# A change to a kernel

A Trainium2 kernel in raw Bass. Each change is traced through the code before it is run; then its result is given, and at the end why.

## The inputs

The reference program's inputs, by name, type and shape:

~~~text
x: float32 [6250, 128]
src: int32 [106250]
dst: int32 [106250]
edge_attr_20: float32 [106250, 20]
edge_weight: float32 [106250]
L0_gnn_W: float32 [128, 128]
L0_gnn_b: float32 [128]
L0_gnn_gamma: float32 [128]
L0_gnn_beta: float32 [128]
L1_gnn_W_in2f: float32 [128, 128]
L1_gnn_W_f1: float32 [128, 20]
L1_gnn_b_f1: float32 [128]
L1_gnn_W_f2: float32 [128, 128]
L1_gnn_b_f2: float32 [128]
L1_gnn_W_o1: float32 [128, 128]
L1_gnn_b_o1: float32 [128]
L1_gnn_W_o2: float32 [128, 128]
L1_gnn_b_o2: float32 [128]
L2_gnn_theta_w: float32 [4, 128, 128]
L2_gnn_theta_b: float32 [4, 128]
L2_gnn_phi_w: float32 [4, 128, 128]
L2_gnn_phi_b: float32 [4, 128]
L3_gnn_W1: float32 [128, 128]
L3_gnn_b1: float32 [128]
L3_gnn_W2: float32 [128, 128]
L3_gnn_b2: float32 [128]
~~~

## The kernel

This version passes the check below. Parts that the changes do not touch are left out, as marked.

~~~python
import concourse.bass as bass
from concourse import mybir
from contextlib import ExitStack
P = 128
N = 6250
E = 106250
F = 128
K_ATTR = 20
NT = -(-N // P)
N_PAD = NT * P
GROUP = 7
SIZES = [6] * 7 + [5, 2]
STARTS = [sum(SIZES[:g]) for g in range(len(SIZES))]
NG = len(SIZES)
GN = GROUP * P
UNROLL = 32
HALF = 16
T = -(-E // (P * UNROLL)) * UNROLL
ITERS = T // UNROLL
# ... lines 20 to 26 stand in the diff
TB = -(-T // P)
BLOCK = 32
BLOCKS = T // BLOCK
BIG = 1.0e38
EPS = 1e-5
ALPHA = 0.01
SMU_S = 2.0 ** 0.5 * 2.5 * (1 - ALPHA)
SMU_G = (1 - ALPHA) / SMU_S
ROW_SUM = E_PAD
ROW_MAX = E_PAD + 1
# ... lines 37 to 42 stand in the diff
def gnn_kernel(nc, x, src, dst, edge_attr, edge_weight, w0, b0, gamma, beta, w_in2f, w_f1, b_f1,
               w_f2, b_f2, w_o1, b_o1, w_o2, b_o2, theta_w, theta_b, phi_w, phi_b, w1, b1, w2, b2, out):
    f32, i32, u32, bf16 = mybir.dt.float32, mybir.dt.int32, mybir.dt.uint32, mybir.dt.bfloat16
    ALU = mybir.AluOpType
    ACT = mybir.ActivationFunctionType
    ds = bass.ds
    ctx = ExitStack()
    with ctx:
        def sb(name, shape, dt=f32):
            return ctx.enter_context(nc.sbuf_tensor(name, shape, dt))
# ... lines 53 to 55 left out
        def sem(name, phase=True):
            s = ctx.enter_context(nc.semaphore(name))
            if phase:
                cleared.append(s)
            return s
        def wait(eng, s, value):
            if not isinstance(value, int) or value > 0:
                eng.wait_ge(s, value)
        def hold(eng, s, value):
            if not isinstance(value, int) or value > 0:
                eng.wait_ge(s, value)
                if not isinstance(value, int):
                    eng.sem_inc(held[eng.engine], 1)
        table = dram("table", (N_PAD, F))
# ... lines 70 to 79 left out
        BASE = sb("BASE", [P, NT, F])
# ... lines 81 to 84 left out
        SRCF = sb("SRCF", [P, T])
        SCAT = sb("SCAT", [P, T])
        ident = sb("ident", [P, P])
        ones = sb("ones", [P, P])
        ones_bf = sb("ones_bf", [2, P], bf16)
        lower = sb("lower", [P, P])
        iota_p = sb("iota_p", [P, 1])
        iota_bf = sb("iota_bf", [P, P], bf16)
        iota_i = sb("iota_i", [P, P], i32)
        iota_pi = sb("iota_pi", [P, 1], i32)
        zeros = sb("zeros", [P, HALF * F])
# ... lines 96 to 102 stand in the diff
            v = WORK[:, k * (T + 8):k * (T + 8) + T + 1]
            return v if dt == f32 else v.bitcast(dt)
        SRC, DP, LOI, HII = (field(k, i32) for k in range(4))
        SRC_LO, SRC_HI, DSTF = (field(k) for k in range(4, 7))
        LOB, HIB = field(7, bf16), field(8, bf16)
        deg = sb("deg", [P, NT])
        last_pad = sb("last_pad", [P, NT + 1])
        dinv = sb("dinv", [P, NT])
        tmpn = sb("tmpn", [P, 8, NT])
        idx_sum = sb("idx_sum", [P, NT], i32)
        idx_max = sb("idx_max", [P, NT], i32)
        idx_first = sb("idx_first", [P, NT], i32)
        seg = sb("seg", [P, 4])
        idx_patch = sb("idx_patch", [P, 1], i32)
        first_dst = sb("first_dst", [P, 1], i32)
        cont_cols = sb("cont_cols", [P, 2, P])
        CONT = sb("CONT", [P, P])
        CHAIN = sb("CHAIN", [P, P])
# ... lines 121 to 128 stand in the diff
        FE = sb("FE", [P, 2, GROUP, F])
        FT = sb("FT", [P, 2, GN])
        raw = NR[:, :, :, :].rearrange("p a b f -> p (a b) f")
        stats = sb("stats", [P, 2 * NG, 6])
        mv = sb("mv", [P, 2, GROUP, 2])
        norm = sb("norm", [P, 2, 3, GROUP])
        bnp = sb("bnp", [P, 8])
        WT = sb("WT", [P, 2, F])
        WO1 = sb("WO1", [P, F])
        WO2G = sb("WO2G", [P, F])
# ... lines 139 to 141 left out
        WE = sb("WE", [P, LAYERS, 2 * F])
# ... lines 143 to 153 left out
        AT = sb("AT", [P, 2, CQ, KA])
# ... lines 155 to 160 left out
        SROW = sb("SROW", [2, 2, HALF * P], bf16)
        banks = [ctx.enter_context(nc.psum_tensor(f"bank{i}", [P, 1024], f32)) for i in range(4)]
        def gsl(g, first=0, n=None):
            a = STARTS[g] + first
            return slice(a, a + (SIZES[g] if n is None else n))
        def group_rows(ap, g):
            return ap[gsl(g).start * P:gsl(g).stop * P, :].rearrange("(t p) f -> p t f", p=P)
        def bank(i, n=1):
            return banks[i // 2][:, i % 2 * 512:(i % 2 + n) * 512]
        loads_s, loads_a, consts = sem("loads_s"), sem("loads_a"), sem("consts")
        order_v, order_p, order_a = sem("order_v"), sem("order_p"), sem("order_a")
        pe_done, cp_done = sem("pe_done"), sem("cp_done")
        blocks_ready, blocks_out = sem("blocks_ready"), sem("blocks_out")
        hot, counted = sem("hot"), sem("counted")
# ... lines 175 to 181 stand in the diff
        attr_in = [sem(f"attr_in{i}") for i in range(2)]
        acc_in = [sem(f"acc_in{i}") for i in range(2)]
        spread, compared = sem("spread"), sem("compared")
        attr_turned, attr_sb = sem("attr_turned"), sem("attr_sb")
        hidden, gelu_done, filtered = sem("hidden"), sem("gelu_done"), sem("filtered")
        expanded, messaged = sem("expanded"), sem("messaged")
        summed, totalled = sem("summed"), sem("totalled")
        held = {e.engine: sem(f"held_{n}") for n, e in (("sp", nc.sync), ("pool", nc.gpsimd))}
        based, bn_ready, bn_root, bn_done = sem("based"), sem("bn_ready"), sem("bn_root"), sem("bn_done")
        rows_used, var_ready, std_ready = sem("rows_used"), sem("var_ready"), sem("std_ready")
        norm_ready, feat_ready = sem("norm_ready"), sem("feat_ready")
        turned, turned_sb = sem("turned"), sem("turned_sb")
# ... lines 194 to 200 stand in the diff
        x_in = sem("x_in", phase=False)
        added = [sem(f"added{k}", phase=False) for k in range(ACCS)]
        class Total:
            gathers = 0
            rows = [0, 0]
            patches = 0
        total = Total()
        def clear():
            with nc.Block() as block:
                @block.sync
# ... lines 211 to 221 left out
        class Steps:
# ... lines 223 to 227 left out
            def join(self):
                wait(self.eng, self.s, self.n)
            def then(self, ins):
                self.did(ins)
                self.join()
        with nc.Block() as block:
            @block.gpsimd
            def _(pool):
# ... lines 236 to 241 left out
                st.did(pool.iota(iota_pi[:], [[1, 1]], base=0, channel_multiplier=1))
                st.did(pool.iota(iota_i[:], [[1, P]], base=0, channel_multiplier=0))
                st.join()
                pool.affine_select(out=ident[:], in_=ones[:], compare_op=ALU.is_equal, fill=0.0,
                                   base=0, pattern=[[-1, P]], channel_multiplier=1)
                pool.affine_select(out=lower[:], in_=ones[:], compare_op=ALU.is_ge, fill=0.0,
                                   base=0, pattern=[[-1, P]], channel_multiplier=1)
                pool.affine_select(out=upper[:], in_=ones[:], compare_op=ALU.is_ge, fill=0.0,
                                   base=0, pattern=[[1, P]], channel_multiplier=-1)
            @block.vector
            def _(dve):
# ... lines 253 to 256 left out
                dve.memset(ones_bf[:], 1.0)
# ... lines 258 to 300 left out
        with nc.Block() as block:
            @block.tensor
            def _(pe):
                for k in range(NW):
                    wait(pe, cp_done, k - 3)
                    nc.tensor.transpose(bank(k % 4)[:, 0:F], raw[:, k, :], ident[:]).then_inc(pe_done, 1)
# ... lines 307 to 309 left out
                for l in range(LAYERS):
                    for k, first in ((4 + l, True), (4 + LAYERS + l, False)):
                        m = nc.tensor.matmul(bank(5)[:, l * F:(l + 1) * F], ones[0:1, :], rowb[:, k, :],
                                             start=first, stop=not first)
                m.then_inc(pe_done, 1)
                pe.wait_ge(order_p, 1)
                pe.wait_ge(cp_done, NW)
                for j in range(QUAD):
                    nc.tensor.transpose(bank(j)[0:KA, 0:F], WB[:, j, :], ident[:])
# ... lines 319 to 322 left out
                m.then_inc(pe_done, 1)
            @block.scalar
            def _(act):
                for k in range(NW):
                    act.wait_ge(pe_done, k + 1)
                    p = bank(k % 4)[:, 0:F]
                    if k < 2:
                        last = act.copy(WT[:, k, :], p)
                    elif k in (2, 4):
                        g, lin = (WF2G, WF2L) if k == 2 else (WO2G, WO2L)
                        act.activation(g[:], p, ACT.Copy, scale=SMU_G)
                        last = act.activation(lin[:], p, ACT.Copy, scale=ALPHA)
                    elif k == 3:
                        last = act.copy(WO1[:], p)
                    else:
                        which, l = divmod(k - 5, LAYERS)
                        last = act.copy(WE[:, l, 0:F] if which == 0 else BASE[:, l, :], p)
                    last.then_inc(cp_done, 1)
                act.wait_ge(pe_done, NW + 1)
                act.copy(bias_o2[:], bank(4)[:, 0:F])
                act.copy(bias_g[:, :, :].rearrange("p a b -> p (a b)"), bank(4)[:, F:3 * F])
                act.copy(bias_e[:, :, :].rearrange("p a b -> p (a b)"), bank(5))
                act.wait_ge(pe_done, NW + 2)
                for j in range(QUAD):
                    act.copy(W1Q[:, j, :], bank(j)[0:KA, 0:F])
                    act.copy(W21Q[:, j, :], bank(4 + j)[0:KA, 0:F] if j > 1 else bank(j)[0:KA, F:2 * F])
                act.activation(cols[:, 5:6], cols[:, 4:5], ACT.Copy, scale=SMU_S)
            @block.gpsimd
            def _(pool):
# ... lines 352 to 356 left out
                pool.affine_select(out=G[:, 0, :], in_=ones[:], compare_op=ALU.is_equal, fill=0.0,
                                   base=1, pattern=[[-1, P]], channel_multiplier=1)
                pool.affine_select(out=G[:, 1, :], in_=ones[:], compare_op=ALU.is_ge, fill=0.0,
                                   base=1 - P, pattern=[[-1, P]], channel_multiplier=1)
            @block.vector
            def _(dve):
# ... lines 363 to 366 left out
                st.did(dve.tensor_copy(SRCF[:], SRC[:, 0:T]))
# ... lines 368 to 385 left out
                st.did(dve.tensor_tensor(SRC_HI[:, 0:T], SRCF[:], SRC_LO[:, 0:T], ALU.subtract))
# ... lines 387 to 394 left out
        OL = WORK[:, 0:BLOCKS * P // 2].bitcast(bf16)
        ohl = OL.rearrange("p (t n) -> p t n", t=BLOCKS)
        OH = WORK[:, BLOCKS * P // 2:BLOCKS * (P + NT + 1) // 2].bitcast(bf16)
        ohh = OH.rearrange("p (t n) -> p t n", t=BLOCKS)[:, :, 0:NT]
        first_free = BLOCKS * (P + NT + 1) // 2
        SRC_T = WORK[:, first_free:first_free + TB * P].bitcast(bf16)
        assert first_free + TB * P <= 4 * (T + 8)
        srct = SRC_T[:, 0:2 * TB * P].rearrange("t (k b p) -> t k b p", k=2, b=TB)
        BLK = NR[:, :, :, :].rearrange("p a b f -> p (a b f)")[:, 0:NT * BLOCK]\
# ... lines 404 to 407 left out
        def table_row(ap, column):
            return bass.IndirectOffsetOnAxis(column.bitcast(u32), 0)
        def node_stats(dve, st, g):
# ... lines 411 to 414 left out
            wait(dve, feat_ready, g - 1)
# ... lines 416 to 419 left out
        def node_scale(dve, st, g):
            s, n = g % 2, SIZES[g]
            dve.wait_ge(std_ready, g + 1)
            st.then(dve.reciprocal(norm[:, s, 1, 0:n], norm[:, s, 0, 0:n]))
            dve.scalar_tensor_tensor(norm[:, s, 2, 0:n], mv[:, s, 0:n, 0], -1.0, norm[:, s, 1, 0:n],
                                     ALU.mult, ALU.mult).then_inc(norm_ready, 1)
        def node_norm(act, g):
# ... lines 427 to 430 left out
            wait(act, turned, g - 1)
            for t in range(n):
                i = act.activation(FE[:, s, t, :], X[:, STARTS[g] + t, :], ACT.Relu,
                                   bias=norm[:, s, 2, t:t + 1], scale=norm[:, s, 1, t:t + 1])
            i.then_inc(feat_ready, 1)
        def turn_features(pe, g, b, source=None):
            for t in range(SIZES[g]):
                m = nc.tensor.transpose(bank(b + t // 4)[:, t % 4 * P:(t % 4 + 1) * P],
                                        FE[:, g % 2, t, :] if source is None else source(t), ident[:])
            return m
        def copy_turned(act, g, b):
            act.wait_ge(turned, g + 1)
            wait(act, projected, g - 1)
# ... lines 444 to 446 left out
        def store_table(sp):
            for g in range(NG):
                sp.wait_ge(table_ready, g + 1)
                sp.dma_start(group_rows(table, g), TBL[:, gsl(g), :]).then_inc(table_out, 16)
        with nc.Block() as block:
            @block.vector
            def _(dve):
                st = Steps(dve, order_v)
                le, tile, upto, last, first, has, root, node = (tmpn[:, k, :] for k in range(8))
# ... lines 456 to 469 left out
                dve.wait_ge(pe_done, 1)
# ... lines 471 to 505 left out
                dve.wait_ge(pe_done, 2)
                st.then(dve.tensor_copy(first, bank(7)[:, 0:NT]))
                dve.tensor_tensor(deg[:], last_pad[:, 1:NT + 1], first, ALU.subtract).then_inc(cp_done, 1)
# ... lines 509 to 522 left out
                st.then(dve.tensor_single_scalar(last, last_pad[:, 1:NT + 1], -1.0, ALU.add))
                for o, row in ((idx_sum, ROW_SUM), (idx_max, ROW_MAX)):
                    st.then(dve.tensor_single_scalar(le, last, -float(row), ALU.add))
                    st.then(dve.tensor_tensor(le, le, has, ALU.mult))
                    st.then(dve.tensor_single_scalar(le, le, float(row), ALU.add))
                    st.then(dve.tensor_copy(o[:], le))
                st.then(dve.tensor_single_scalar(node, node, float(E_PAD), ALU.add))
                st.then(dve.tensor_tensor(le, first, node, ALU.subtract))
                st.then(dve.tensor_tensor(le, le, has, ALU.mult))
                st.then(dve.tensor_tensor(le, le, node, ALU.add))
# ... lines 533 to 538 left out
            def _(pe):
                def first_product(g):
                    pe.wait_ge(feat_ready, g + 1)
                    wait(pe, turned_sb, g)
                    turn_features(pe, g, 2).then_inc(turned, 1)
                    pe.wait_ge(turned_sb, g + 1)
                    wait(pe, evicted, g)
# ... lines 546 to 557 left out
                nc.tensor.matmul(bank(6)[:, 0:P], cont_cols[:, 0, :], ident[:], start=True, stop=True)
                nc.tensor.matmul(bank(6)[:, P:2 * P], cont_cols[:, 1, :], ident[:], start=True,
                                 stop=True).then_inc(pe_done, 1)
                first_product(0)
                for k in range(2 * TB):
                    which, b = divmod(k, TB)
                    w = min(P, T - b * P)
                    wait(pe, src_sb, k)
                    nc.tensor.transpose(bank(1)[0:w, 0:P], (SRC_HI, SRC_LO)[which][:, b * P:b * P + w],
                                        ident[:]).then_inc(src_turned, 1)
# ... lines 568 to 570 left out
                nc.tensor.matmul(bank(7)[:, 0:NT], G[:, 0, :], last_pad[:, 1:NT + 1], start=True, stop=False)
                nc.tensor.matmul(bank(7)[:, 0:NT], G[:, 1, :], last_pad[:, 0:NT], start=False,
                                 stop=True).then_inc(pe_done, 1)
                for g in range(NG):
                    pe.wait_ge(ht_scaled, g + 1)
                    wait(pe, table_ready, g - 1)
# ... lines 577 to 580 left out
            def _(act):
# ... lines 582 to 587 left out
                for g in range(NG):
# ... lines 589 to 594 left out
                    for k in range(2 * TB):
# ... lines 596 to 598 left out
                        act.copy(srct[0:w, which, b, :], bank(1)[0:w, 0:P]).then_inc(src_sb, 1)
# ... lines 600 to 603 left out
                for g in range(NG):
                    h = HT[:, STARTS[g] * P:(STARTS[g] + SIZES[g]) * P]
                    act.activation(h, h, ACT.Identity, bias=bnp[:, 6:7], scale=bnp[:, 4:5])\
# ... lines 607 to 610 left out
            def _(pool):
                pool.wait_ge(blocks_ready, 1)
                pool.wait_ge(blocks_out, 32)
                for k, tiles in enumerate(splits):
                    for t in tiles:
                        pool.indirect_dma_start(BLK[:, t, :], None, dst_blocks,
                                                table_row(dst_blocks, idx_first[:, t:t + 1]))\
                            .then_inc(rows_landed[k], 16)
                    total.rows[k] += 16 * len(tiles)
            @block.sync
            def _(sp):
                n = 0
                def store(o, i):
                    nonlocal n
                    sp.dma_start(o, i).then_inc(loads_s, 16)
                    n += 16
# ... lines 627 to 629 left out
                store(run_rows[ROW_SUM:ROW_SUM + 1, :], zeros[0:1, 0:F])
                store(run_rows[ROW_MAX:ROW_MAX + 1, :], neutral[0:1, :])
                store(attr_pad.rearrange("e k -> (e k)")[0:E * K_ATTR].rearrange("(a b) -> a b", a=50),
                      edge_attr.rearrange("e k -> (e k)").rearrange("(a b) -> a b", a=50))
                store(attr_pad[E:E + P, :], zeros[:, 0:K_ATTR])
                left = E_PAD - E - P
                if left > 0:
                    store(attr_pad[E + P:E_PAD, :], zeros[0:left, 0:K_ATTR])
                for k in range(ACCS):
                    rows = acc_dram[k].rearrange("(p t) f -> p (t f)", p=P)
                    for a, w in pieces((NT + 1) * F, HALF * F):
                        store(rows[:, a:a + w], zeros[:, 0:w])
                sp.wait_ge(src_sb, 2 * TB)
                for k in range(2):
                    rows = src_rows[k, :].rearrange("(t p) -> t p", p=P)
                    full = T // P
                    store(rows[0:full * P, :].rearrange("(b t) p -> t b p", t=P), srct[:, k, 0:full, :])
                    store(rows[full * P:T, :], srct[0:T - full * P, k, full, :])
# ... lines 648 to 651 left out
        def update(block, index, base, post, norm_x, weights, finish, before=None, scatter=False):
# ... lines 653 to 655 left out
            def firsts_out(pool, g):
                if g == 0:
                    for h in range(2):
                        pool.wait_ge(zeroed[h], 16 * ITERS)
                pool.wait_ge(table_ready, g + 1)
                for t in range(SIZES[g]):
                    k = STARTS[g] + t
                    pool.indirect_dma_start(fill_rows, table_row(fill_rows, idx_first[:, k:k + 1]),
                                            TBL[:, k, :], None).then_inc(firsts, 16)
            @block.gpsimd
            def _(pool):
                if "pool" in before:
                    before["pool"](pool)
                if index is not None:
                    for g in range(NG):
                        s = g % 2
                        wait(pool, rows_used, g - 1)
                        for t in range(SIZES[g]):
                            k = STARTS[g] + t
                            pool.indirect_dma_start(NR[:, s, t, :], None, run_rows,
                                                    table_row(run_rows, index[:, k:k + 1]))\
# ... lines 677 to 684 left out
            def _(dve):
# ... lines 686 to 688 left out
                def front(g):
                    s = g % 2
                    if index is not None:
                        dve.wait_ge(rows_landed[s], base[s] + 16 * sum(SIZES[s:g + 1:2]))
                        if not norm_x:
                            wait(dve, turned, g - 1)
# ... lines 695 to 726 left out
            def _(pe):
                if "pe" in before:
                    before["pe"](pe)
                for g in range(NG):
                    pe.wait_ge(feat_ready if norm_x else rows_used, g + 1)
                    wait(pe, turned_sb, g)
                    turn_features(pe, g, 0).then_inc(turned, 1)
                    pe.wait_ge(turned_sb, g + 1)
                    wait(pe, table_ready, g - 1 if len(weights) == 1 else g)
                    if on_v is not None and on_a is not None:
                        wait(pe, based, g)
                    for k, weight in enumerate(weights):
                        for t in range(SIZES[g]):
                            first = 2 + 2 * (k if len(weights) > 1 else g % 2)
                            m = nc.tensor.matmul(bank(first + t // 4)[:, t % 4 * F:(t % 4 + 1) * F],
                                                 FT[:, g % 2, t * P:(t + 1) * P], weight,
                                                 start=True, stop=True)
                    m.then_inc(projected, 1)
            @block.sync
            def _(sp):
                if "sp" in before:
                    before["sp"](sp)
# ... lines 749 to 776 stand in the diff
                pool.indirect_dma_start(run_rows, table_row(run_rows, idx_patch[:]), patch[:, 1, :], None)\
                    .then_inc(patched, 16)
# ... lines 779 to 807 stand in the diff
                                                     bank(q % 2)[:, j % QUAD * P:(j % QUAD + 1) * P],
# ... lines 809 to 815 stand in the diff
                st.then(dve.tensor_tensor(carry_t[:, 0, 1:P], bank(0)[:, 0:P - 1],
                                          (CONT_R if maximum else CONT)[:, 1:P],
                                          ALU.add if maximum else ALU.mult))
                dve.tensor_tensor_scan(carry_t[:, 1, :], (CHAIN_R if maximum else CHAIN)[:],
                                       carry_t[:, 0, :], neutral_value, op0, op1).then_inc(cp_done, 1)
                dve.wait_ge(pe_done, 2)
# ... lines 822 to 828 stand in the diff
                    st.join()
                    st.then(dve.tensor_tensor(SCAT[:], SCAT[:], trash, ALU.mult))
# ... lines 831 to 850 stand in the diff
            def sp_part(sp):
# ... lines 852 to 886 stand in the diff
            before = passing(maximum, times, total.patches + times * 32, leaders)
            base = [total.rows[s] + times * 16 * sum(SIZES[s::2]) for s in range(2)]
# ... lines 889 to 895 stand in the diff
        def post_gcn(bias):
            def post(dve, st, g, s):
                rows = NR[:, s, 0:SIZES[g], :]
                st.then(dve.tensor_tensor(rows, rows, TBL[:, gsl(g), :], ALU.add))
                st.then(dve.tensor_tensor(rows, rows, per_node(g), ALU.mult))
                if bias is None:
                    return dve.scalar_tensor_tensor(X[:, gsl(g), :], rows, 0.0, X[:, gsl(g), :],
                                                    ALU.max, ALU.add)
                return dve.tensor_tensor(FE[:, s, 0:SIZES[g], :], rows,
                                         bias_g[:, bias, :].unsqueeze(1).to_broadcast([P, SIZES[g], F]), ALU.add)
# ... lines 906 to 912 left out
        def plain_rows(act, g):
            for t, n, ps in products(g):
                i = act.copy(TBL[:, gsl(g, t, n), :], ps)
# ... lines 916 to 921 left out
        def edgeconv_rows(bias, theta_bank=2, phi_bank=4):
# ... lines 923 to 927 left out
            def on_a(act, g):
                for t, n, ps in products(g, theta_bank):
                    i = act.copy(TBL[:, gsl(g, t, n), :], ps)
# ... lines 931 to 934 left out
        QI = UNROLL // QUAD
        attr_view = attr_pad.rearrange("(p t) k -> p (t k)", t=T)
        with nc.Block() as block:
            @block.gpsimd
            def _(pool):
                pool.indirect_dma_start(HX[:, 2 * QUAD - 1, :], None, table,
                                        bass.IndirectOffsetOnAxis(first_dst[:].bitcast(u32), 0))\
                    .then_inc(patched, 16)
                def body(it):
                    for j in range(UNROLL):
                        h, a = j // HALF, j % ACCS
                        if j % HALF == 0:
                            hold(pool, staged, it * 2 + h + 1)
                        n = it * (16 * UNROLL // ACCS) + 16 * (j // ACCS)
                        hold(pool, added[a], n)
                        if j % QUAD == 0:
                            hold(pool, totalled, it * QI + j // QUAD + 1)
                        pool.indirect_dma_start(
                            acc_dram[a],
                            bass.IndirectOffsetOnAxis(stage[:, h, j % HALF:j % HALF + 1].bitcast(u32), 0),
                            TOT[:, j // QUAD % 2, a * F:(a + 1) * F], None, compute_op=ALU.add).then_inc(added[a], 16)
                body(0)
                with pool.Fori(1, ITERS) as it:
                    body(it)
# ... lines 959 to 961 left out
            def _(sp):
                def fill(c, h, part, used):
                    n = HALF // 2
                    hold(sp, expanded, used)
                    sp.dma_start(FILL[:, h, part * n:(part + 1) * n, :].rearrange("p t f -> p (t f)"),
                                 fill_view[:, ds((c * HALF + part * n) * F, n * F)]).then_inc(fill_in[h], 16)
                def body(it):
                    for h in range(2):
                        c = it * 2 + h
                        fill(c, h, 0, (c - 2) * HALF + HALF // 2)
                        hold(sp, attr_turned, (c - 1) * CQ)
                        sp.dma_start(AT[:, h, :, 0:KA - 1],
                                     attr_view[:, ds(c * HALF * K_ATTR, HALF * K_ATTR)]
                                     .rearrange("p (q k) -> p q k", q=CQ)).then_inc(attr_in[h], 16)
                        hold(sp, spread, (c - 1) * CQ)
                        sp.dma_start(SROW[:, h, :], src_rows[:, ds(c * HALF * P, HALF * P)])\
                            .then_inc(rows_in[h], 16)
                        fill(c, h, 1, (c - 1) * HALF)
                body(0)
                with sp.Fori(1, ITERS) as it:
                    body(it)
            @block.tensor
            def _(pe):
                def turn(it, q):
                    n, q = it * QI + q, q % (2 * QI)
                    h, k = q // CQ % 2, q % CQ
                    if k == 0:
                        pe.wait_ge(attr_in[h], (it + q // QI) * 16 + 16)
                    wait(pe, attr_sb, n)
                    nc.tensor.transpose(bank(0)[0:KA, 0:P], AT[:, h, k, :], ident[:])\
                        .then_inc(attr_turned, 1)
                def spread_src(it, q):
                    n, q = it * QI + q, q % (2 * QI)
                    h, k = q // CQ % 2, q % CQ
                    if k == 0:
                        pe.wait_ge(rows_in[h], (it + q // QI) * 16 + 16)
                    wait(pe, compared, (n - 1) * QUAD)
                    nc.tensor.matmul(bank(6 + q % 2), ones_bf[:], SROW[:, h, k * QUAD * P:(k + 1) * QUAD * P],
                                     start=True, stop=True).then_inc(spread, 1)
                def hide(it, q):
                    n = it * QI + q
                    pe.wait_ge(attr_sb, n + 1)
                    wait(pe, gelu_done, n - 1)
# ... lines 1005 to 1008 left out
                def filters(it, q):
                    n = it * QI + q
                    pe.wait_ge(gelu_done, n + 1)
                    wait(pe, messaged, (n - 1) * QUAD)
# ... lines 1013 to 1017 left out
                def sum_same(it, q):
                    n = it * QI + q
                    pe.wait_ge(compared, (n + 1) * QUAD)
                    pe.wait_ge(messaged, (n + 1) * QUAD)
                    wait(pe, totalled, n)
# ... lines 1023 to 1026 left out
                def body(it, first=False, last=False):
                    for q in range(QI):
                        if not last or q + 2 < QI:
                            turn(it, q + 2)
                            spread_src(it, q + 2)
                        if not last or q + 1 < QI:
                            hide(it, q + 1)
                        filters(it, q)
                        if not first or q > 0:
                            if q > 0:
                                sum_same(it, q - 1)
                            else:
                                sum_same(it - 1, QI - 1)
# ... lines 1040 to 1044 left out
                body(0, first=True)
                with pe.Fori(1, ITERS - 1) as it:
                    body(it)
                body(ITERS - 1, last=True)
                sum_same(ITERS - 1, QI - 1)
            @block.scalar
            def _(act):
                def copy_attr(it, q):
                    n = it * QI + q
                    act.wait_ge(attr_turned, n + 1)
                    wait(act, filtered, n - 3)
                    act.copy(ATT[:, q % 4, :], bank(0)[0:KA, 0:P]).then_inc(attr_sb, 1)
                def gelu(it, q):
                    n = it * QI + q
                    act.wait_ge(hidden, n + 1)
                    wait(act, filtered, n - 1)
                    act.activation(GH[:, q % 2, :], bank(2 + q % 2), ACT.Gelu, scale=SMU_S)\
                        .then_inc(gelu_done, 1)
                def copy_totals(it, q):
                    n = it * QI + q
                    act.wait_ge(summed, n + 1)
                    for a in range(ACCS):
                        wait(act, added[a], (n - 1) * 16)
                    act.copy(TOT[:, q % 2, :], bank(1)).then_inc(totalled, 1)
                def body(it, first=False, last=False):
                    for q in range(QI):
                        if q % CQ == 0:
                            h = q // CQ
                            for a in range(ACCS):
                                wait(act, added[a], (it * 2 + h - 1) * (16 * HALF // ACCS))
                            act.copy(stage[:, h, :], SCAT[:, ds(it * UNROLL + h * HALF, HALF)])\
                                .then_inc(staged, 1)
                        if not last or q + 2 < QI:
                            copy_attr(it, q + 2)
                        if not last or q + 1 < QI:
                            gelu(it, q + 1)
                        if not first or q > 0:
                            if q > 0:
                                copy_totals(it, q - 1)
                            else:
                                copy_totals(it - 1, QI - 1)
# ... lines 1086 to 1088 left out
                body(0, first=True)
                with act.Fori(1, ITERS - 1) as it:
                    body(it)
                body(ITERS - 1, last=True)
                copy_totals(ITERS - 1, QI - 1)
            @block.vector
            def _(dve):
                dve.wait_ge(patched, total.patches + 16)
                def expand(it, q):
                    n = it * QI + q
                    h = q // CQ % 2
                    for j in range(QUAD):
                        t, k, s = n * QUAD + j, q % CQ * QUAD + j, q % 2 * QUAD + j
                        if k == 0:
                            dve.wait_ge(fill_in[h], (it + q // QI) * 32 + 32)
                        wait(dve, messaged, t - 2 * QUAD + 1)
                        wait(dve, expanded, t)
                        dve.scalar_tensor_tensor(HX[:, s, :], HX[:, s - 1 if s else 2 * QUAD - 1, :],
                                                 KEEP[:, ds(t, 1)], FILL[:, h, k, :], ALU.mult, ALU.add)\
                            .then_inc(expanded, 1)
                        if j == 0:
                            dve.wait_ge(spread, n + 1)
                            wait(dve, summed, n - 3)
                        dve.scalar_tensor_tensor(SAME[:, q % 4, j, :],
                                                 bank(6 + q % 2)[:, j * P:(j + 1) * P], SRCF[:, ds(t, 1)],
                                                 lower[:], ALU.is_equal, ALU.mult).then_inc(compared, 1)
                def message(it, q):
                    n = it * QI + q
                    dve.wait_ge(filtered, n + 1)
                    wait(dve, summed, n - 1)
                    dve.wait_ge(expanded, (n + 1) * QUAD)
                    for j in range(QUAD):
                        dve.scalar_tensor_tensor(MSG[:, q % 2, j, :],
                                                 bank(4 + q % 2)[:, j * F:(j + 1) * F],
                                                 WEIGHT[:, ds(n * QUAD + j, 1)], HX[:, q % 2 * QUAD + j, :],
                                                 ALU.mult, ALU.mult).then_inc(messaged, 1)
                def body(it, last=False):
                    for q in range(QI):
                        if not last or q + 1 < QI:
                            expand(it, q + 1)
                        message(it, q)
                expand(0, 0)
                body(0)
                with dve.Fori(1, ITERS - 1) as it:
                    body(it)
# ... lines 1134 to 1150 left out
        with nc.Block() as block:
            @block.sync
            def _(sp):
                def table_rows(g):
                    sp.wait_ge(table_ready, g + 1)
                    sp.dma_start(group_rows(table, g), TBL[:, gsl(g), :]).then_inc(table_out, 16)
                for g in range(NG):
                    s = g % 2
                    wait(sp, agg_turned, g - 1)
# ... lines 1160 to 1199 left out
            def _(pe):
                for g in range(NG + 2):
                    s = g % 2
                    if g < NG:
                        pe.wait_ge(rows_used, g + 1)
                        wait(pe, based, g - 2)
                        turn_features(pe, g, 0, lambda t: ACC[:, s, 0, t, :]).then_inc(agg_turned, 1)
                    if g >= 2:
                        pe.wait_ge(feat_ready, g - 1)
                        wait(pe, table_ready, g - 2)
                        turn_features(pe, g - 2, 6).then_inc(turned, 1)
                    if g < NG:
                        pe.wait_ge(agg_sb, g + 1)
                        wait(pe, gelu_done, g)
# ... lines 1214 to 1218 left out
                    if g >= 2:
                        b = g - 2
                        pe.wait_ge(turned_sb, b + 1)
                        wait(pe, based, b)
# ... lines 1223 to 1228 left out
                    if g < NG:
                        pe.wait_ge(gelu_done, g + 1)
                        wait(pe, evicted, g)
# ... lines 1232 to 1267 left out
        last = passing(False, 0, total.patches)
        base = list(total.rows)
        with nc.Block() as block:
            @block.gpsimd
            def _(pool):
                last["pool"](pool)
                for g in range(NG):
                    s = g % 2
                    wait(pool, rows_used, g - 1)
# ... lines 1277 to 1282 left out
            def _(dve):
                st = Steps(dve, order_v)
                last["dve"](dve, st)
                for g in range(NG):
                    s = g % 2
                    rows = NR[:, s, 0:SIZES[g], :]
                    dve.wait_ge(rows_landed[s], base[s] + 16 * sum(SIZES[s:g + 1:2]))
# ... lines 1290 to 1327 left out
~~~

## The check

Each version is built for the chip and then run in the instruction-level simulator with its race detector on. The run must end, and the outputs must be finite and agree with the reference within bounds. A version can fail by a data race, a semaphore race, a deadlock, NaN or inf, wrong values, a read of memory that it has not written, or a refusal by the build. The simulator fills memory that was never written with NaN and refuses most reads of bytes that still belong to an earlier tile. The race detector takes semaphore waits and drains, with what follows from them, as order. Queue order serves between TensorE's matmuls and transposes, except in the row-tile case below; on another engine it does not order a compute instruction's write after an earlier compute instruction's read, whatever the distance. It also counts as data races, when nothing orders them, two engines on one PSUM bank and 32-partition quadrant, reads included; two matmuls from different row tiles of one tiling mode into one bank and quadrant; and two Pool instructions in which different Q7 cores both read or both write the same 16 partitions, the cores being counted from each operand's start partition. A wait on an engine's compute instruction covers its earlier compute instructions. Most reads of SBUF or PSUM bytes last written under another tensor's name are refused, padding included.

## Change 1, to the kernel above

~~~diff
--- before.py
+++ after.py
@@ -20,7 +20,10 @@
 E_PAD = P * T
 FULL = E // T
 REST = E - FULL * T
-RING = 8
+SLOTS = 32
+BUFS = 4
+SPAN = BUFS * HALF
+ROUNDS = T // SPAN
 QUAD = 4
 CQ = HALF // QUAD
 ACCS = 4
@@ -37,6 +40,7 @@
 LAYERS = 4
 KA = QUAD * K_ATTR + 1
 NW = 5 + 2 * LAYERS
+assert T % SPAN == 0 and SPAN == 2 * SLOTS
 assert sum(SIZES) == NT and max(SIZES) <= GROUP and T % BLOCK == 0 and E < E_PAD
 def pieces(n, per):
     return [(t, min(per, n - t)) for t in range(0, n, per)]
@@ -96,7 +100,7 @@
         neutral = sb("neutral", [2, F])
         no_node = sb("no_node", [1, BLOCK])
         WORK = sb("WORK", [P, 4 * HALF * F])
-        RUN = WORK[:, 0:2 * HALF * F].rearrange("p (h t f) -> p h t f", h=2, t=HALF)
+        RUN = WORK[:, :].rearrange("p (b t f) -> p b t f", b=BUFS, t=HALF)
         FILL = WORK[:, 2 * HALF * F:].rearrange("p (h t f) -> p h t f", h=2, t=HALF)
         ACC = WORK[:, 0:2 * ACCS * GROUP * F].rearrange("p (s k t f) -> p s k t f", s=2, k=ACCS, t=GROUP)
         def field(k, dt=f32):
@@ -121,8 +125,8 @@
         CONT_R = sb("CONT_R", [P, P])
         CHAIN_R = sb("CHAIN_R", [P, P])
         upper = CONT_R
-        stage = sb("stage", [P, 2, HALF], i32)
-        G = sb("G", [P, RING, F])
+        stage = sb("stage", [P, BUFS, HALF], i32)
+        G = sb("G", [P, 8, F])
         carry_t = sb("carry_t", [P, 2, P])
         patch = sb("patch", [P, 2, F])
         NR = sb("NR", [P, 2, GROUP, F])
@@ -175,7 +179,7 @@
         ht_scaled, ht_turned = sem("ht_scaled"), sem("ht_turned")
         src_turned, src_sb = sem("src_turned"), sem("src_sb")
         staged, reduced = sem("staged"), sem("reduced")
-        stored = [sem(f"stored{i}") for i in range(2)]
+        stored = [sem(f"stored{i}") for i in range(BUFS)]
         zeroed = [sem(f"zeroed{i}") for i in range(2)]
         rows_in = [sem(f"rows_in{i}") for i in range(2)]
         fill_in = [sem(f"fill_in{i}") for i in range(2)]
@@ -194,7 +198,7 @@
         projected, table_ready, evicted = sem("projected"), sem("table_ready"), sem("evicted")
         table_out = sem("table_out")
         agg_turned, agg_sb, agg_projected = sem("agg_turned"), sem("agg_sb"), sem("agg_projected")
-        landed = [sem(f"landed{i}", phase=False) for i in range(RING)]
+        landed = [sem(f"landed{i}", phase=False) for i in range(SLOTS)]
         rows_landed = [sem(f"rows_landed{i}", phase=False) for i in range(2)]
         patched = sem("patched", phase=False)
         firsts = sem("firsts", phase=False)
@@ -749,28 +753,30 @@
                 store_table(sp)
                 sp.wait_ge(table_out, 16 * NG)
         def passing(maximum, times, pbase, leaders=False):
-            base = total.gathers + times * (16 * T // RING)
+            base = total.gathers + times * (16 * T // SLOTS)
             scale = RESET if maximum else KEEP
             op0, op1 = (ALU.add, ALU.max) if maximum else (ALU.mult, ALU.add)
             neutral_value = -BIG if maximum else 0.0
             tail = ((0, 8), (8, 6), (14, 2))
-            stored_all = (16 * ITERS, 16 * (ITERS - 1 + len(tail)))
+            stored_all = [16 * ROUNDS] * (BUFS - 1) + [16 * (ROUNDS - 1 + len(tail))]
             def pool_part(pool):
                 def body(it):
-                    for j in range(UNROLL):
-                        h, s = j // HALF, j % RING
-                        if j % HALF == 0:
-                            hold(pool, staged, it * 2 + h + 1)
-                        if j % 2 == 0:
-                            hold(pool, reduced, it * UNROLL + j - RING + 2)
-                        pool.indirect_dma_start(G[:, s, :], None, table,
-                                                table_row(table, stage[:, h, j % HALF:j % HALF + 1]))\
-                            .then_inc(landed[s], 16)
+                    for j in range(SPAN):
+                        b, k = j // HALF, j % HALF
+                        if k == 0:
+                            c = it * BUFS + b
+                            hold(pool, staged, c + 1)
+                            hold(pool, stored[b], it * 16)
+                            hold(pool, reduced, (c - 1) * HALF)
+                        pool.indirect_dma_start(RUN[:, b, k, :], None, table,
+                                                table_row(table, stage[:, b, k:k + 1]))\
+                            .then_inc(landed[j % SLOTS], 16)
                 body(0)
-                with pool.Fori(1, ITERS) as it:
+                pool.addr_align(256)
+                with pool.Fori(1, ROUNDS) as it:
                     body(it)
-                for h in range(2):
-                    pool.wait_ge(stored[h], stored_all[h])
+                for b in range(BUFS):
+                    pool.wait_ge(stored[b], stored_all[b])
                 pool.indirect_dma_start(patch[:, 0, :], None, run_rows, table_row(run_rows, idx_patch[:]))\
                     .then_inc(patched, 16)
                 pool.wait_ge(cp_done, 2)
@@ -779,29 +785,28 @@
                 hold(pool, patched, pbase + 32)
             def act_part(act):
                 def body(it):
-                    for h in range(2):
-                        wait(act, reduced, (it * 2 + h - 1) * HALF)
-                        act.copy(stage[:, h, :], SRCF[:, ds(it * UNROLL + h * HALF, HALF)]).then_inc(staged, 1)
+                    for b in range(BUFS):
+                        wait(act, reduced, (it * BUFS + b - BUFS + 1) * HALF)
+                        act.copy(stage[:, b, :], SRCF[:, ds((it * BUFS + b) * HALF, HALF)]).then_inc(staged, 1)
                 body(0)
-                with act.Fori(1, ITERS) as it:
+                act.addr_align(256)
+                with act.Fori(1, ROUNDS) as it:
                     body(it)
             def dve_part(dve, st):
-                st.then(dve.memset(RUN[:, 1, HALF - 1, :], neutral_value))
+                st.then(dve.memset(RUN[:, BUFS - 1, HALF - 1, :], neutral_value))
                 def body(it):
-                    for j in range(UNROLL):
-                        h, k, s = j // HALF, j % HALF, j % RING
-                        t = it * UNROLL + j
-                        if k == 0:
-                            wait(dve, stored[h], it * 16)
-                        dve.wait_ge(landed[s], base + it * (16 * UNROLL // RING) + 16 * (j // RING + 1))
+                    for j in range(SPAN):
+                        b, k = j // HALF, j % HALF
+                        t = it * SPAN + j
+                        dve.wait_ge(landed[j % SLOTS], base + it * (16 * SPAN // SLOTS) + 16 * (j // SLOTS + 1))
                         wait(dve, reduced, t)
-                        hp, kp = (h, k - 1) if k else (1 - h, HALF - 1)
-                        dve.scalar_tensor_tensor(RUN[:, h, k, :], RUN[:, hp, kp, :], scale[:, ds(t, 1)],
-                                                 G[:, s, :], op0, op1).then_inc(reduced, 1)
+                        bp, kp = (b, k - 1) if k else ((b - 1) % BUFS, HALF - 1)
+                        dve.scalar_tensor_tensor(RUN[:, b, k, :], RUN[:, bp, kp, :], scale[:, ds(t, 1)],
+                                                 RUN[:, b, k, :], op0, op1).then_inc(reduced, 1)
                         if leaders:
                             q = j // QUAD
                             if j % QUAD == 0:
-                                dve.wait_ge(spread, it * (UNROLL // QUAD) + q + 1)
+                                dve.wait_ge(spread, it * (SPAN // QUAD) + q + 1)
                                 wait(dve, compared, t - QUAD)
                             dve.scalar_tensor_tensor(FT[:, 0, j % (2 * QUAD) * P:(j % (2 * QUAD) + 1) * P]
                                                      if j % (2 * QUAD) < GROUP else NR[:, 0, 0, :],
@@ -809,7 +814,8 @@
                                                      SRCF[:, ds(t, 1)], lower[:], ALU.is_equal, ALU.mult,
                                                      accum_out=SCAT[:, ds(t, 1)]).then_inc(compared, 1)
                 body(0)
-                with dve.Fori(1, ITERS) as it:
+                dve.addr_align(256)
+                with dve.Fori(1, ROUNDS) as it:
                     body(it)
                 st.then(dve.memset(carry_t[:, 0, :], neutral_value))
                 dve.wait_ge(pe_done, 1)
@@ -822,7 +828,7 @@
                 dve.wait_ge(patched, pbase + 16)
                 dve.tensor_tensor(patch[:, 1, :], patch[:, 0, :], bank(1)[:, 0:P], op1).then_inc(cp_done, 1)
                 if leaders:
-                    trash = FILL[:, 0, 0:7, :].rearrange("p a b -> p (a b)")[:, 0:T]
+                    trash = G[:, :, :].rearrange("p a f -> p (a f)")[:, 0:T]
                     st.then(dve.tensor_single_scalar(seg[:, 3:4], iota_p[:], float(N_PAD), ALU.add))
                     st.did(dve.tensor_single_scalar(SCAT[:], SCAT[:], 1.0, ALU.is_equal))
                     st.did(dve.tensor_scalar(trash, SRCF[:], seg[:, 3:4], None, ALU.subtract))
@@ -831,20 +837,20 @@
                     st.then(dve.tensor_scalar(SCAT[:], SCAT[:], seg[:, 3:4], None, ALU.add))
             def pe_part(pe):
                 def body(it):
-                    for q in range(UNROLL // QUAD):
-                        h, k = q // CQ, q % CQ
+                    for q in range(SPAN // QUAD):
+                        c, k = q // CQ, q % CQ
                         if k == 0:
-                            pe.wait_ge(rows_in[h], it * 16 + 16)
-                        wait(pe, compared, it * UNROLL + (q - 1) * QUAD)
-                        nc.tensor.matmul(bank(q % 2), ones_bf[:], SROW[:, h, k * QUAD * P:(k + 1) * QUAD * P],
+                            pe.wait_ge(rows_in[c % 2], it * (8 * BUFS) + 16 * (c // 2) + 16)
+                        wait(pe, compared, it * SPAN + (q - 1) * QUAD)
+                        nc.tensor.matmul(bank(q % 2), ones_bf[:], SROW[:, c % 2, k * QUAD * P:(k + 1) * QUAD * P],
                                          start=True, stop=True).then_inc(spread, 1)
                 if leaders:
                     body(0)
-                    with pe.Fori(1, ITERS) as it:
+                    with pe.Fori(1, ROUNDS) as it:
                         body(it)
                     pe.wait_ge(compared, T)
                 pe.wait_ge(reduced, T)
-                nc.tensor.transpose(bank(0)[:, 0:P], RUN[:, 1, HALF - 1, :], ident[:]).then_inc(pe_done, 1)
+                nc.tensor.transpose(bank(0)[:, 0:P], RUN[:, BUFS - 1, HALF - 1, :], ident[:]).then_inc(pe_done, 1)
                 pe.wait_ge(cp_done, 1)
                 nc.tensor.transpose(bank(1)[:, 0:P], carry_t[:, 1, :], ident[:]).then_inc(pe_done, 1)
                 pe.wait_ge(cp_done, 2)
@@ -852,35 +858,36 @@
                 def load_src(c, h):
                     hold(sp, spread, (c - 1) * CQ)
                     sp.dma_start(SROW[:, h, :], src_rows[:, ds(c * HALF * P, HALF * P)]).then_inc(rows_in[h], 16)
-                def store(c, h, first, n):
+                def store(c, b, first, n):
                     hold(sp, reduced, c * HALF + first + n)
                     sp.dma_start(run_view[:, ds((c * HALF + first) * F, n * F)],
-                                 RUN[:, h, first:first + n, :].rearrange("p t f -> p (t f)")).then_inc(stored[h], 16)
+                                 RUN[:, b, first:first + n, :].rearrange("p t f -> p (t f)")).then_inc(stored[b], 16)
                 def body(it, last=False):
-                    for h in range(2):
-                        c = it * 2 + h
+                    for b in range(BUFS):
+                        c = it * BUFS + b
                         if leaders:
-                            if not (last and h == 1):
-                                load_src(c + 1, 1 - h)
-                            hold(sp, zeroed[h], it * 16)
+                            if not (last and b == BUFS - 1):
+                                load_src(c + 1, (b + 1) % 2)
+                            hold(sp, zeroed[b % 2], it * (8 * BUFS) + 16 * (b // 2))
                             hold(sp, reduced, c * HALF + HALF // 2)
                             sp.dma_start(fill_view[:, ds(c * HALF * F, HALF * F)], zeros[:])\
-                                .then_inc(zeroed[h], 16)
-                        if last and h == 1:
+                                .then_inc(zeroed[b % 2], 16)
+                        if last and b == BUFS - 1:
                             for first, n in tail:
-                                store(c, h, first, n)
+                                store(c, b, first, n)
                         else:
-                            store(c, h, 0, HALF)
+                            store(c, b, 0, HALF)
                 if leaders:
                     load_src(0, 0)
                 body(0)
-                with sp.Fori(1, ITERS - 1) as it:
+                sp.addr_align(256)
+                with sp.Fori(1, ROUNDS - 1) as it:
                     body(it)
-                body(ITERS - 1, last=True)
-                for h in range(2):
-                    sp.wait_ge(stored[h], stored_all[h])
+                body(ROUNDS - 1, last=True)
+                for b in range(BUFS):
+                    sp.wait_ge(stored[b], stored_all[b])
                     if leaders:
-                        sp.wait_ge(zeroed[h], 16 * ITERS)
+                        sp.wait_ge(zeroed[b % 2], 16 * ITERS)
             return {"pool": pool_part, "act": act_part, "dve": dve_part, "pe": pe_part, "sp": sp_part}
         def layer(maximum, index, post, norm_x, weights, finish, times=0, runs=1, leaders=False,
                   scatter=False):
@@ -889,7 +896,7 @@
             with nc.Block() as block:
                 update(block, index, base, post, norm_x, weights, finish, before, scatter)
             clear()
-            total.gathers += runs * (16 * T // RING)
+            total.gathers += runs * (16 * T // SLOTS)
             total.patches += runs * 32
             for s in range(2):
                 total.rows[s] += runs * 16 * sum(SIZES[s::2])
~~~

### Trace

1. Hunks in order.
 - Constants: `RING` goes; `SLOTS=32`, `BUFS=4`, `SPAN=64`, `ROUNDS=T//SPAN` and an assert come.
 - `RUN` becomes all of `WORK` as four buffers, so it now overlies `FILL`. `stage` gets four rows. `G` keeps eight.
 - `stored` goes from 2 to 4 semaphores, `landed` from 8 to 32.
 - Pool part: gathers land directly in `RUN[:, b, k, :]`, with three waits per chunk.
 - ACT part: `stage` has four buffers.
 - DVE part: the reduction works in place, and its `stored` wait goes.
 - `trash` moves from `FILL` to `G`.
 - PE and SP parts: rounds of four chunks; `SROW` and `zeroed` stay two-deep.
 - `total.gathers` is counted by `SLOTS`. `addr_align(256)` appears on Pool, ACT, DVE and SP.

2. Constants and space. 106250/4096 rounds up to 26, so `ITERS`=26, T=832, `ROUNDS`=13; 832 = 13*64 and 64 = 2*32, so the assert holds. There are 52 chunks of 16. `WORK` has 4*16*128 = 8192 columns, and four buffers of 2048 fill it exactly. `stage` grows by 128 bytes per partition and nothing else grows. Semaphores rise by 26; the declarations in print come to roughly 105, and the Trainium skill's overview gives 256 per core. Nothing is refused here on the printed lines. Whether `addr_align` takes 256 cannot be read from the code; it names no memory and changes no order.

3. Does an old view of `WORK` stay live while all of it is overwritten? The first half was already `RUN`'s. In the second half, columns 4096 up, lie parts of fields 4 to 8 (field 4 starts at 3360; field 8 ends near 7553). `SRC_HI` and `SRC_LO` are transposed in the block before the passes, and `srct` ends at 2314+896=3210. The printed lines of `passing` read `SRCF`, `KEEP`, `RESET`, `SCAT` and `lower`. `FILL` is loaded only in the later edge block and `ACC` used in a block after that. The declarations of `KEEP` and `RESET` are left out, but the list of `field` views is printed whole and holds neither. No printed reader is harmed.

4. Gather against the earlier occupant of the buffer. The lines are `hold(pool, staged, c + 1)`, `hold(pool, stored[b], it * 16)`, `hold(pool, reduced, (c - 1) * HALF)`.
 - Round 0: c=0 and c=1 skip the last two waits; c=2 waits reduced>=16; c=3 waits reduced>=32.
 - Round 1, b=0: c=4 waits stored[0]>=16, which is chunk 0's store complete, and reduced>=48.
 - Round 12, b=3: c=51 waits stored[3]>=192 and reduced>=800; the twelve stores of rounds 0 to 11 give 192.

 Row 15 of chunk c-4 is also read by t=(c-3)*16, the first step of chunk c-3. That needs reduced>=(c-3)*16+1, and (c-1)*16 exceeds it. So both the store's read and DVE's last read precede the overwrite.

5. What of the seed `memset(RUN[:, BUFS - 1, HALF - 1, :])`? Step t=0 reads it with bp=(0-1)%4=3, kp=15. The gather that overwrites it is in chunk 3, behind reduced>=32, and the memset is joined before t=0. It survives long enough and is ordered before the overwrite.

6. Can different increments meet a `landed` wait? Slot j%32 for chunk c was last used by chunk c-2 at the same k. The gather of c is behind reduced>=(c-1)*16, so every step of chunk c-2 has passed its own landed wait. One DMA is outstanding per semaphore, which the Trainium skill's DMA page asks for ("One semaphore per in-flight slot"). Values: t=0 waits base+16; j=32 waits base+32; round 1, j=0 waits base+48; round 12, j=63 waits base+384+32=base+416. The base advances by 16*832/32=416 a pass, in both `base` and `total.gathers`. They agree.

7. DVE lost its `stored[h]` wait before writing `RUN`. Is that write unordered against the old store? Pool waits on `stored[b]` before issuing the gather, the gather raises `landed`, and DVE waits on `landed`. The order follows through. The operation writes exactly its second input's bytes, at the same addresses with the same row shape; a two-tensor operation does not run in the split 2-port mode whose overlap is warned of, and here the ranges coincide fully. `wait(dve, reduced, t)` orders the read of the previous row. Both inputs are SBUF and start at partition 0, so no quadrant mismatch arises.

8. `stage`. ACT waits reduced>=(c-3)*16 before writing buffer b for chunk c; at c=4 this is 16, meaning chunk 0's gathers landed and have used their indices. At c=51 it is 768. Pool needs staged>=c+1. The later edge block uses only h=0,1 of the four rows, which is in bounds.

9. Cycle of waits? Chunk c's gather needs chunk c-2 reduced and chunk c-4 stored; chunk c-4's store needs only its own reduction plus, with leaders, the SP items ahead of it. With c=4: SP for chunk 0 issues `load_src(1)` with no wait, waits reduced>=8 for the zero fill, then reduced>=16 and stores. For chunk 1 it holds spread>=4, which PE supplies from `SROW` row 0 as compares advance. Chunks 0 and 1 are gathered without either wait, so progress starts; each later need points to a lower chunk. No cycle.

10. Leaders' counts. PE, local c: rows_in[c%2] >= it*32+16*(c//2)+16; round 0 gives 16,16,32,32, and round 12, c=3 gives 384+32=416, against 26 loads per parity. `load_src(c+1)` holds spread>=4c, so chunk c-1, the same `SROW` half, is fully read. Bank q%2 is rewritten after compared>=it*64+(q-1)*4, covering group q-2, its last reader. DVE waits spread>=it*16+q+1, matching 16 matmuls a round. Both `SPAN//QUAD`=16 and the chunk count of four are even, so the parities carry across rounds.

11. `zeroed`: chunk c holds it*32+16*(b//2), which is the number of earlier fills on that parity; the total is 26 each, so the `16 * ITERS` waits remain right. `stored_all`: 208,208,208 and 16*(12+3)=240; buffer 3 gets 12 full stores and the tail stores of 8, 6 and 2 rows in `body(12, last=True)`. These sum to 16 rows and their reduced thresholds end at 832.

12. Tail. PE transposes `RUN[:, 3, 15, :]`, the place of t=831, after reduced>=832. The overlapping store only reads it. Pool waits for all four `stored` before the patch gather, as the DRAM rows need.

13. `trash` in `G`: 832 of 1024 columns, written whole by `tensor_scalar` before the multiply, with `st.join()` between. The shift matrices in `G[:, 0:2]` are last read, in print, by the bank(7) matmuls in an earlier block. Leaving it in `FILL` would have landed on `RUN`; the move avoids even that overlap.

14. A remaining question is the number of gathers in flight: up to two chunks, 32 gathers of 128 rows. `firsts_out` in the passing code already issues each group's indirect DMAs, up to six, with no wait between them. At 16 bytes per descriptor, 32*128 descriptors per side are 64 KiB, and the ring side described by the Trainium skill spans 16 partitions of a 16 KiB carveout. It fits.

15. Weighing: no fault is found. The riskiest new access is the gather landing in `RUN[:, b, k, :]` while old rows may still be being stored or read, closed by `hold(pool, stored[b], it * 16)` with `hold(pool, reduced, (c - 1) * HALF)`; the second also keeps one DMA per `landed` slot. Residual doubt lies in the left-out aliases and `addr_align`. The forecast is a pass.

Verdict before the run: it passes the check (chance of passing: 86 in 100).

### Result

The version passed the check.

## Why change 1 passed

A near version failed with a data race:

~~~text
RaceCondition: Single-core race (core 0)
WRITE(NR) without proper synchronization with prior op READ(NR) which is DVE instruction #1956, but this WRITE is only synchronized with DVE instructions through #1952. The current op is SDMA packets on SWDGE queue 0 (qPoolDynamic) engines 0,1,2,3,4,5,6,7,8,9,10,11,12,13,14,15 (#883 on engine 0).
Prior Instruction I-3572 : DVE TensorTensor wait:S[order_v]>=6 out=[dt.float32@SCAT_set:[[832, 128], [1, 832]]] in=[dt.float32@SCAT_set:[[832, 128], [1, 832]], dt.float32@NR_set:[[1792, 128], [1, 832]]] op=AluOpType.mult  update:S[order_v]++1
[cut]
~~~

From that version to this one:

~~~diff
--- before.py
+++ after.py
@@ -829,5 +829,5 @@
                 dve.tensor_tensor(patch[:, 1, :], patch[:, 0, :], bank(1)[:, 0:P], op1).then_inc(cp_done, 1)
                 if leaders:
-                    trash = NR[:, :, :, :].rearrange("p a b f -> p (a b f)")[:, 0:T]
+                    trash = G[:, :, :].rearrange("p a f -> p (a f)")[:, 0:T]
                     st.then(dve.tensor_single_scalar(seg[:, 3:4], iota_p[:], float(N_PAD), ALU.add))
                     st.did(dve.tensor_single_scalar(SCAT[:], SCAT[:], 1.0, ALU.is_equal))
~~~

The place that most easily breaks is the scratch `trash` of the leaders pass. All of `WORK` is now `RUN`, so `FILL` is a run buffer, and the change gives the scratch another home.

In the near version it was `NR`. The message names the pair: DVE instruction #1956, the TensorTensor that multiplies `SCAT` by 832 columns of `NR`, and a DMA on `qPoolDynamic` that writes `NR`. Likely that DMA is the first gather `pool.indirect_dma_start(NR[:, s, t, :], ...)` of `update`, since `wait(pool, rows_used, g - 1)` asks nothing for g=0 and 1.

Pool's last word from DVE is `pool.wait_ge(cp_done, 2)`, raised by the `patch[:, 1, :]` instruction. Four DVE instructions follow it up to the multiply, which fits #1952 and #1956. `st.then` makes only DVE wait, not Pool.

Now `trash` lies in `G`. Gathers land in `RUN`, so no printed line writes `G` by DMA any more, and the scratch is written and read by DVE alone, with `st.join()` between. In the kernel before the change the scratch lay in `FILL`, which no printed line of `update` writes.

The deciding rule is from the check and the message: a read must be ordered, by semaphore waits or drains and what follows from them, before another queue's write to the same bytes. The gather side holds by `stored[b]` and `reduced`.

The trace in hindsight. The forecast was right. Steps 4, 6 and 7 hold: their values (16, 192, 800, 416) recount correctly, and the gather into `RUN` is ordered behind the store, the last reader and the slot's previous use.

Step 13 is thin: it asks who used `G` before and checks the join, but not which DMA writes the scratch's home afterwards, the hazard that failed in the near version.

Step 3 rests partly on left-out declarations, step 2 leaves `addr_align` open, and step 14's ring capacity is a guess. The pass settles the first two for the check; for the chip's ring it settles nothing (not run).

To carry over. When a change moves a scratch view into another buffer, list the next phase's DMA writers of that buffer and check that their issuing queue is ordered, by semaphore waits or drains and what follows from them, after the scratch's last reader, not just after an earlier instruction of that engine.
